# A change to a kernel

A Trainium2 kernel in raw Bass. Each change is traced through the code before it is run; then its result is given, and at the end why.

## The inputs

From the reference program:

~~~python
kernel_name = 'mk_vit_tower_cls_d1_tok_img256_r4_722f26'
~~~

The reference program's inputs, by name, type and shape:

~~~text
x: float32 [4, 64, 128, 64]
cls_tok: float32 [1, 1, 64]
L0_tok_W: float32 [64, 1152]
L0_attn_Wq: float32 [64, 64]
L0_attn_bq: float32 [64]
L0_attn_Wk: float32 [64, 64]
L0_attn_bk: float32 [64]
L0_attn_Wv: float32 [64, 64]
L0_attn_bv: float32 [64]
L0_attn_beta: float32 [2]
L0_ffn_Wg: float32 [64, 8]
L0_ffn_bg: float32 [8]
L0_ffn_W1: float32 [8, 64, 256]
L0_ffn_b1: float32 [8, 256]
L0_ffn_W2: float32 [8, 256, 64]
L0_ffn_b2: float32 [8, 64]
~~~

## The kernel

This version passes the check below. Parts that the changes do not touch are left out, as marked.

~~~python
from contextlib import ExitStack
import numpy as np
import concourse.bass as bass
from concourse import mybir
F32 = mybir.dt.float32
F16 = mybir.dt.float16
ALU = mybir.AluOpType
ACT = mybir.ActivationFunctionType
AX_X = mybir.AxisListType.X
B, C, T, V = 4, 64, 128, 64
PATCH, STRIDE = 16, 8
NP = T // STRIDE
NBLK = NP + 1
NF = 2 * (PATCH // 2 + 1)
D = 64
SEQ = V * NP
TILES = SEQ // 128
ALL = B * TILES + 1
CLS = B * SEQ
COLS = CLS + B
E, H = 8, 256
# ... lines 22 to 27 left out
XB = NBLK * 4 * V
OG = 128 // NF
OGROUPS = -(-64 // OG)
OBANK = 512 // (OG * PATCH)
def build(nc, x, cls_tok, wf, wqk, wv, beta, wg, bg, w1, b1, w2, b2,
          dft, ident, qtab, ktab, negmask, before, sel, out):
    ctx = ExitStack()
    with ctx:
        def sb(name, shape, dt=F32):
            return ctx.enter_context(nc.sbuf_tensor(name, shape, dt))
        def sem(name):
            return ctx.enter_context(nc.semaphore(name))
        xs = sb("xs", [128, B * XB])
        def later(first, n):
            assert first + n <= B * XB
            return xs[:, first:first + n]
        AD, AE = ALL * D, ALL * E * E
# ... lines 45 to 49 left out
        normed2 = later(own, AD).rearrange("p (t d) -> p t d", d=D)
# ... lines 51 to 53 left out
        esum = later(own + 2 * AD + 2 * AE, SEQ)
        eterm = later(own + 2 * AD + 2 * AE + SEQ, SEQ)
        ident32 = sb("ident32", [128, 128])
        ident16 = sb("ident16", [128, 128], F16)
        wf_sb = sb("wf_sb", [OG * NF, OGROUPS, 128])
        dft_sb = sb("dft_sb", [OG * NF, OG * PATCH])
        G = sb("G", [128, 4, 2, 64])
        parts = sb("parts", [128, SEQ])
        fold = sb("fold", [128, D])
# ... lines 63 to 103 left out
        sel_sb = sb("sel_sb", [128, E // 2, 128], F16)
        wgf = sb("wgf", [128, E])
        GA = sb("GA", [128, E], F16)
        GB = sb("GB", [128, E], F16)
        bg_sb = sb("bg_sb", [128, E])
        before_sb = sb("before_sb", [128, E * E])
        logits = sb("logits", [128, ALL, E])
        rank = sb("rank", [128, ALL, E])
        top = sb("top", [128, ALL])
        expd = sb("expd", [128, ALL, E])
        chosen = sb("chosen", [128, ALL, E])
        csum = sb("csum", [128, 2, ALL])
        weights = sb("weights", [128, ALL, E])
        weights16 = sb("weights16", [128, ALL, E], F16)
        hcls = sb("hcls", [128, HT, B])
        ocls = sb("ocls", [B, E, D])
        scls = sb("scls", [B, D])
        rcls = sb("rcls", [B, 1])
        ps = ctx.enter_context(nc.psum_tensor("ps", [128, 8, 512], F32))
# ... lines 123 to 128 stand in the diff
        proj_w_landed = sem("proj_w_landed")
        aug_landed = sem("aug_landed")
        ktab_landed = sem("ktab_landed")
        cls_landed = sem("cls_landed")
        ffn_w_landed = sem("ffn_w_landed")
        gate_w_landed = sem("gate_w_landed")
        stored = sem("stored")
        ones_set = sem("ones_set")
        consts_set = sem("consts_set")
        ident16_set = sem("ident16_set")
        emb_w_summed = sem("emb_w_summed")
        emb_w_ready = sem("emb_w_ready")
        qaug_scaled = sem("qaug_scaled")
        qaug_split = sem("qaug_split")
        qaug_ready = sem("qaug_ready")
        w1_hi = sem("w1_hi")
        w1_lo = sem("w1_lo")
        emb_done = sem("emb_done")
        parts_copied = sem("parts_copied")
# ... lines 148 to 160 left out
        hi_again = sem("hi_again")
        q_hi = sem("q_hi")
        q_lo = sem("q_lo")
        k_hi = sem("k_hi")
        k_lo = sem("k_lo")
# ... lines 166 to 216 left out
        term_ready = sem("term_ready")
        sum_ready = sem("sum_ready")
# ... lines 219 to 229 left out
        PAIRS = E // 2
        def tile_count(c):
            return TILES if c < B else 1
        def tiles_of(c):
            return slice(c * TILES, c * TILES + tile_count(c))
        def tokens_of(c):
            return slice(c * SEQ, c * SEQ + 128 * tile_count(c))
        def wT_count(c):
            return SEQ if c < B else B
        def wT_cols(c):
            return slice(c * SEQ, c * SEQ + wT_count(c))
        GATE_PARTS = (slice(0, (B - 1) * TILES), slice((B - 1) * TILES, ALL))
        N2 = B + 1
        LAST_SIDE = ("class scores", "T0", "T1", "T2", "G0", "class sums")
        BEFORE = {2: ("S0",), 3: ("T4",), 4: ("S1",), 5: ("W2",), 6: ("S2",), 7: ("W4", "S3")}
        AFTER = {1: ("W0",), 2: ("T3",), 3: ("W1",), 4: ("G1",), 5: ("hidden",), 6: ("W3",), 7: ("outputs",)}
        def high(x):
            return Hh[x % 2][:, x // 2 % 4, :]
        def low(x):
            return Hl[x % 2][:, x // 2 % 4, :]
        def tile_at(x):
# ... lines 251 to 266 stand in the diff
                    sp.wait_ge(x_landed[b - 1], 64)
                    sp.sem_inc(x_ready, 1)
            sp.wait_ge(x_landed[B - 1], 64)
            sp.sem_inc(x_ready, 1)
            for b in range(B):
                sp.dma_start(KA[64:128, b * SEQ:(b + 1) * SEQ], ktab[:, 0:SEQ]).then_inc(ktab_landed, 16)
            sp.dma_start(KA[64:128, CLS:COLS], ktab[:, SEQ:SEQ + B]).then_inc(ktab_landed, 16)
            w1_d = w1.rearrange("e d h -> d e h")
            for g in range(2):
                sp.dma_start(w1f[64 * g:64 * g + 64, 0:E * H].rearrange("p (e h) -> p e h", e=E), w1_d).then_inc(ffn_w_landed, 16)
            sp.dma_start(w2_sb[:, :, :], w2.rearrange("e (j p) d -> p (e j) d", p=128)).then_inc(ffn_w_landed, 16)
            sp.dma_start(b1_sb[:, :], b1).then_inc(ffn_w_landed, 16)
            sp.wait_ge(b2_cleared, 1)
            for g in range(2):
                sp.dma_start(b2f[32 * g:32 * g + E, :], b2).then_inc(b2_landed, 16)
            sp.dma_start(sel_sb[:, :, :], sel.rearrange("p (a m) -> p a m", m=128)).then_inc(ffn_w_landed, 16)
            for g in range(2):
                sp.dma_start(wgf[64 * g:64 * g + 64, :], wg).then_inc(gate_w_landed, 16)
            sp.dma_start(bg_sb[:, :], bg.rearrange("(a e) -> a e", a=1).broadcast_to([128, E])).then_inc(gate_w_landed, 16)
            sp.dma_start(before_sb[:, :], before.broadcast_to([128, E * E])).then_inc(gate_w_landed, 16)
            with sp.Fori(0, B - 1) as b:
                sp.wait_ge(tokens_done, b + 1)
                sp.dma_start(out[bass.ds(b, 1), 1:SEQ + 1, :].rearrange("a (i p) d -> p (a i) d", p=128),
                             h_tok[:, bass.ds(b * TILES, TILES), :]).then_inc(stored, 16)
            for k in range(2):
                sp.wait_ge(tokens_done, B + k)
                sp.dma_start(out[B - 1, 1 + 512 * k:513 + 512 * k, :].rearrange("(i p) d -> p i d", p=128),
                             h_tok[:, (B - 1) * TILES + 4 * k:(B - 1) * TILES + 4 * k + 4, :]).then_inc(stored, 16)
# ... lines 295 to 301 stand in the diff
            act.dma_start(h_tok[0:B, B * TILES, :], cls_tok[0].broadcast_to([B, D])).then_inc(cls_landed, 16)
            act.dma_start(wqk_sb[:, :], wqk).then_inc(proj_w_landed, 16)
            act.dma_start(wv_sb[:, :], wv).then_inc(proj_w_landed, 16)
# ... lines 305 to 310 stand in the diff
            def copy_parts(b, first):
                act.wait_ge(emb_done, b + 1)
                if not first:
                    act.wait_ge(tok_done, b)
                for a in range(2):
                    rows = slice(64 * a, 64 * a + 64)
                    by_patch = banks(0, 3)[rows, V * a:V * (a + NP)].rearrange("p (n v) -> p v n", v=V)
                    nc.scalar.activation(parts[rows, :].rearrange("p (v n) -> p v n", n=NP), by_patch, ACT.Copy).then_inc(parts_copied, 1)
            def project_hi(k, cols, n):
                act.wait_ge(qk_done, k + 1)
                nc.scalar.activation(QB[0:64, cols], banks(6, 2)[0:64, 0:n], ACT.Copy, scale=QSCALE).then_inc(q_hi, 1)
                nc.scalar.activation(KB[64:128, cols], banks(6, 2)[64:128, 0:n], ACT.Copy).then_inc(k_hi, 1)
            square(0, B, 1)
            copy_parts(0, True)
            project_hi(0, slice(CLS, COLS), B)
            square(1, 128, TILES)
            with act.Fori(0, B - 1) as b:
                copy_parts(b + 1, False)
                project_hi(b + 1, bass.ds(b * SEQ, SEQ), SEQ)
                square(b + 2, 128, TILES)
            project_hi(B, slice((B - 1) * SEQ, B * SEQ), SEQ)
            act.wait_ge(ffn_w_landed, 80)
            nc.scalar.activation(WA[:, :], w1f[:, 0:E * H], ACT.Copy, scale=WSCALE).then_inc(w1_hi, 1)
            act.wait_ge(tok_done, B)
            nc.scalar.activation(W2A, w2_sb[:, :, :], ACT.Copy, scale=WSCALE).then_inc(w2_hi, 1)
            act.wait_ge(gate_w_landed, 64)
            nc.scalar.activation(GA[:, :], wgf[:, :], ACT.Copy, scale=WSCALE).then_inc(w1_hi, 1)
            act.wait_ge(b2_landed, 32)
            nc.scalar.activation(B2A[:, :], b2f[:, :], ACT.Copy).then_inc(b2_hi, 1)
            def row_of_maxima(b):
                for k in range(2):
                    act.wait_ge(side_full[k], side(b, 10, k))
                    nc.scalar.activation(QA[64:65, bass.ds(b * SEQ + 512 * k, 512)], ps[64:65, 6 + k, :],
                                         ACT.Copy).then_inc(side_free[k], 1)
            def exponentials(b, last=False):
                for t in range(TILES):
# ... lines 347 to 356 left out
                    if t == 2 and not (isinstance(b, int) and b == 0):
                        square(N2 + b - 1, 128, TILES)
                    if last and 1 <= t <= len(LAST_SIDE):
                        beside(LAST_SIDE[t - 1])
            def beside(what):
# ... lines 362 to 367 left out
                elif what[0] == "T":
                    c = int(what[1])
                    act.wait_ge(n2_T, c + 1)
                    nc.scalar.activation(FA[0:64, tokens_of(c)], banks(6, 2)[0:64, 0:128 * tile_count(c)], ACT.Copy).then_inc(f_hi, 1)
                elif what == "G1":
                    gate_exponentials(1)
                elif what[0] == "W":
# ... lines 375 to 377 left out
                    nc.scalar.activation(wT[0:64, wT_cols(c)], banks(6, 2)[0:64, 0:wT_count(c)], ACT.Copy).then_inc(wT_copied, 1)
                elif what[0] == "S":
                    copy_spread(0, int(what[1]))
                elif what == "hidden":
                    act.wait_ge(hcls_biased, 1)
                    nc.scalar.activation(hcls[:, :, :], hcls[:, :, :], ACT.Gelu).then_inc(hcls_gelu, 1)
            def copy_spread(b, p):
                act.wait_ge(spread_done, b * PAIRS + p + 1)
                if not (isinstance(b, int) and b == 0 and p < 2):
                    act.wait_ge(term_ready, 2 * (b * PAIRS + p - 1))
                nc.scalar.activation(wspread[:, p % 2, :], banks(6, 2), ACT.Copy, scale=1.0 / WSCALE).then_inc(spread_copied, 1)
# ... lines 389 to 408 left out
            def experts(b, first=False, last=False):
                for u in range(HT // 2):
                    for x in (2 * u + 2, 2 * u + 3):
                        if x < HT or not last:
                            gelu(b, x)
                    if first:
                        for what in BEFORE.get(u, ()) + AFTER.get(u, ()):
                            beside(what)
                    elif u % 2 == 1:
                        copy_spread(b, u // 2)
            gelu(0, 0)
            gelu(0, 1)
            square(N2 + B - 1, 128, TILES + 1)
            experts(0, first=True)
            with act.Fori(1, B - 1) as b:
                experts(b)
            experts(B - 1, last=True)
            act.wait_ge(ocls_step, 4)
            act.dma_start(out[:, 0, :], h_tok[0:B, B * TILES, :]).then_inc(stored, 16)
        @block.vector
# ... lines 429 to 450 stand in the diff
            nc.vector.tensor_copy(qhi[96:128, :], qtab_sb[96:128, :]).then_inc(qaug_split, 1)
            dve.wait_ge(qaug_split, 1)
            nc.vector.scalar_tensor_tensor(QA[96:128, 0:SEQ], qhi[96:128, 0:SEQ], qcol[96:128, 1:2],
                                           qtab_sb[96:128, 0:SEQ], ALU.mult, ALU.add).then_inc(qaug_ready, 1)
            nc.vector.scalar_tensor_tensor(QA[96:128, CLS:COLS], qhi[96:128, SEQ:SEQ + B], qcol[96:128, 1:2],
                                           qtab_sb[96:128, SEQ:SEQ + B], ALU.mult, ALU.add).then_inc(qaug_ready, 1)
            dve.wait_ge(qaug_ready, 1)
            for b in range(1, B):
                nc.vector.tensor_copy(QA[96:128, b * SEQ:(b + 1) * SEQ], QA[96:128, 0:SEQ]).then_inc(qaug_ready, 1)
            def spread(a, shape):
                return a.unsqueeze(2).broadcast_to(shape)
            def norm_centre(k, src, rows, tiles):
                r, s = slice(0, rows), slice(0, tiles)
                nc.vector.tensor_reduce(stats[r, 0, s], src, AX_X, ALU.add).then_inc(ln_sum, 1)
                dve.wait_ge(ln_sum, k + 1)
                nc.vector.tensor_scalar(stats[r, 1, s], stats[r, 0, s], 1.0 / D, None, ALU.mult).then_inc(ln_mean, 1)
                dve.wait_ge(ln_mean, k + 1)
                nc.vector.tensor_tensor(centred[r, s, :], src, spread(stats[r, 1, s], [rows, tiles, D]), ALU.subtract).then_inc(ln_centred, 1)
            def norm_variance(k, rows, tiles):
                r, s = slice(0, rows), slice(0, tiles)
                dve.wait_ge(ln_squared, k + 1)
                nc.vector.tensor_reduce(stats[r, 2, s], squares[r, s, :], AX_X, ALU.add).then_inc(ln_sumsq, 1)
                dve.wait_ge(ln_sumsq, k + 1)
                nc.vector.tensor_scalar(stats[r, 3, s], stats[r, 2, s], 1.0 / D, EPS, ALU.mult, ALU.add).then_inc(ln_var, 1)
            def norm_scale(k, rows, tiles, to=None):
                r, s = slice(0, rows), slice(0, tiles)
                dve.wait_ge(ln_rstd, k + 1)
                nc.vector.tensor_tensor(normed[r, s, 0, :] if to is None else to, centred[r, s, :], spread(stats[r, 4, s], [rows, tiles, D]), ALU.mult).then_inc(ln_done, 1)
            def take_transposed(k, n):
                dve.wait_ge(norm_T, k + 1)
                nc.vector.tensor_copy(xT[0:D, 0:n], banks(4, 2)[0:D, 0:n]).then_inc(xT_copied, 1)
            def project_low_queries(k, cols, n):
                dve.wait_ge(q_hi, k + 1)
                nc.vector.tensor_copy(QA[0:64, cols], QB[0:64, cols]).then_inc(hi_again, 1)
                nc.vector.scalar_tensor_tensor(QB[64:128, cols], banks(6, 2)[0:64, 0:n], QSCALE, QB[0:64, cols],
                                               ALU.mult, ALU.subtract).then_inc(q_lo, 1)
            def project_low_keys(k, cols, n):
                dve.wait_ge(k_hi, k + 1)
                nc.vector.tensor_copy(KA[0:64, cols], KB[64:128, cols]).then_inc(hi_again, 1)
                nc.vector.tensor_tensor(KB[0:64, cols], banks(6, 2)[64:128, 0:n], KB[64:128, cols], ALU.subtract).then_inc(k_lo, 1)
# ... lines 491 to 501 left out
                tokens = h_tok[:, bass.ds(b * TILES, TILES), :]
                nc.vector.tensor_copy(tokens, ps[:, 3, :].rearrange("p (t d) -> p t d", d=D)).then_inc(tok_copied, 1)
                apart(dve)
                dve.wait_ge(tok_copied, b + 1)
                norm_centre(b + 1, tokens, 128, TILES)
            for free in (v_copied, q_lo, k_lo):
                dve.sem_inc(free, 1)
            dve.wait_ge(cls_landed, 16)
            norm_centre(0, h_tok[0:B, B * TILES:ALL, :], B, 1)
            norm_variance(0, B, 1)
            norm_scale(0, B, 1)
            take_transposed(0, B)
            project_lo(0, slice(CLS, COLS), B)
            dve.wait_ge(v_done, 1)
            nc.vector.tensor_copy(Vc[:, 0:D], ps[0:1, 4, 0:D]).then_inc(v_copied, 1)
            dve.sem_inc(v_hi, 1)
            take_tokens(0)
            norm_variance(1, 128, TILES)
            norm_scale(1, 128, TILES)
# ... lines 521 to 530 stand in the diff
                nc.vector.tensor_copy(mpart[:, :, 2], ps[:, 0, 0:TILES]).then_inc(mcls_max, 1)
                nc.vector.tensor_copy(mcls[:, 2:3], ps[0:1, 0, TILES:TILES + 1]).then_inc(first_free, 1)
                dve.wait_ge(first_full, 2)
                nc.vector.tensor_reduce(mcls[:, 0:2], ps[0:1, 2:4, :], AX_X, ALU.max).then_inc(first_free, 1)
            def first_maxima(first, last):
# ... lines 536 to 547 stand in the diff
                dve.wait_ge(mcls_ready, b)
                dve.wait_ge(side_full[0], side(b, 0, 0))
                nc.vector.tensor_copy(mpart[:, :, 2], ps[:, 6, 0:TILES]).then_inc(mcls_max, 1)
                nc.vector.tensor_copy(mcls[:, 2:3], ps[0:1, 6, TILES:TILES + 1]).then_inc(side_free[0], 1)
                for k in range(2):
                    dve.wait_ge(side_full[k], side(b, 1, k))
                    nc.vector.tensor_reduce(mcls[:, k:k + 1], ps[0:1, 6 + k, :], AX_X, ALU.max).then_inc(side_free[k], 1)
            def tile_maxima(b, first, last):
                for i in range(first, last):
                    for k in range(2):
                        dve.wait_ge(side_full[k], side(b, 2 + i, k))
                        nc.vector.tensor_reduce(mpart[:, i, k:k + 1], ps[:, 6 + k, :], AX_X, ALU.max).then_inc(side_free[k], 1)
            def all_maxima(b):
                if isinstance(b, int) and b == 0:
                    dve.wait_ge(first_free, TILES + 2)
                else:
                    for k in range(2):
                        dve.wait_ge(side_free[k], side(b, 9, k))
                nc.vector.tensor_reduce(mneg[:, :], mpart[:, :, :], AX_X, ALU.max, negate=True).then_inc(m_ready, 1)
                nc.vector.tensor_reduce(QA[64:65, bass.ds(CLS + b, 1)], mcls[:, 0:3], AX_X, ALU.max, negate=True).then_inc(mcls_ready, 1)
            def second_centre(c):
                apart(dve)
                dve.wait_ge(attn_added, c + 2)
                norm_centre(N2 + c, h_tok[:, bass.ds(c * TILES, TILES), :], 128, TILES)
            def second_scale(c):
                norm_scale(N2 + c, 128, TILES, normed2[:, bass.ds(c * TILES, TILES), :])
# ... lines 574 to 588 left out
            def gate_ranks(q):
# ... lines 590 to 594 left out
                step(q, 1, nc.vector.scalar_tensor_tensor(lg, ps[:, 6, E * s.start:E * s.stop].rearrange("p (t e) -> p t e", e=E), 1.0 / WSCALE,
                                                          bg_sb[:, :].unsqueeze(1).broadcast_to([128, n, E]), ALU.mult, ALU.add))
# ... lines 597 to 602 left out
                step(q, 6, nc.vector.scalar_tensor_tensor(flat(diff), flat(diff), 0.0, flat(equal), ALU.is_gt, ALU.add))
            def gate_weights(q):
                s = GATE_PARTS[q]
                n = s.stop - s.start
                step(q, 7, nc.vector.tensor_reduce(rank[:, s, :], diff[:, s, :, :], AX_X, ALU.add))
                dve.wait_ge(gate_exp, q + 1)
                step(q, 8, nc.vector.scalar_tensor_tensor(chosen[:, s, :], rank[:, s, :], 2.0, expd[:, s, :], ALU.is_lt, ALU.mult))
                step(q, 9, nc.vector.tensor_reduce(csum[:, 0, s], chosen[:, s, :], AX_X, ALU.add))
# ... lines 611 to 615 left out
            def split(b, x):
                dve.wait_ge(gelu_done, b * HT + x + 1)
                if not (isinstance(b, int) and b == 0 and x < 8):
                    before = x // 2 - 4
                    if before % 2 == 0:
                        dve.wait_ge(first_done, b * PAIRS + before // 2 + 1)
                    else:
                        dve.wait_ge(pair_done, b * PAIRS + before // 2 + 1)
# ... lines 624 to 644 left out
            with dve.Fori(1, B - 1) as b:
# ... lines 646 to 649 left out
                norm_variance(N2 + b - 1, 128, TILES)
# ... lines 651 to 656 left out
            second_centre(c)
            norm_variance(N2 + c, 128, TILES)
            dve.wait_ge(cq_exp, 3)
            nc.vector.tensor_tensor(diagonal(Pzl), Pz32[:, :].rearrange("p (b t) -> p b t", b=B), diagonal(Pzh), ALU.subtract).then_inc(cq_split, 1)
            norm_low(0)
            second_scale(c)
            for c in range(1, B - 1):
                norm_low(c)
            dve.wait_ge(wcur_cleared, 1)
            gate_ranks(0)
            mine = h_tok[0:B, B * TILES, :]
            dve.wait_ge(cq_acc, 1)
            nc.vector.reciprocal(rcls[:, :], ps[0:B, 7, D:D + 1]).then_inc(cq_recip, 1)
            dve.wait_ge(cq_recip, 1)
            nc.vector.scalar_tensor_tensor(mine, ps[0:B, 7, 0:D], rcls[:, :], mine, ALU.mult, ALU.add).then_inc(cq_added, 1)
            normalise(B - 1)
            dve.wait_ge(attn_added, B + 1)
            dve.wait_ge(cq_added, 1)
            norm_centre(N2 + B - 1, h_tok[:, (B - 1) * TILES:ALL, :], 128, TILES + 1)
# ... lines 676 to 683 stand in the diff
                dve.wait_ge(fold_done, b + 1)
                nc.vector.tensor_tensor(tokens, ps[:, 6, :].rearrange("p (t d) -> p t d", d=D), tokens, ALU.add).then_inc(tokens_done, 1)
            def beside(what):
                if what[0] == "T":
                    norm_low(int(what[1]))
                elif what == "G1":
                    gate_ranks(1)
                elif what == "hidden":
                    gate_weights(1)
                    dve.wait_ge(hcls_done, 1)
                    nc.vector.scalar_tensor_tensor(hcls[:, :, :], ps[:, 6, 0:HT * B].rearrange("p (n c) -> p n c", c=B), 1.0 / WSCALE,
                                                   b1_sb[:, :].unsqueeze(2).broadcast_to([128, HT, B]), ALU.mult, ALU.add).then_inc(hcls_biased, 1)
                elif what == "outputs":
                    dve.wait_ge(ocls_done, 1)
                    nc.vector.tensor_tensor(ocls[:, :, :], ps[0:B, 7, :].rearrange("p (e d) -> p e d", d=D),
                                            weights[0:B, B * TILES, :].unsqueeze(2).broadcast_to([B, E, D]), ALU.mult).then_inc(ocls_step, 1)
                    nc.vector.tensor_tensor(mine, ps[0:B, 6, 0:D], mine, ALU.add).then_inc(ocls_step, 1)
                    dve.wait_ge(ocls_step, 2)
                    nc.vector.tensor_reduce(scls[:, :], ocls[:, :, :].rearrange("p e d -> p d e"), AX_X, ALU.add).then_inc(ocls_step, 1)
                    dve.wait_ge(ocls_step, 3)
                    nc.vector.tensor_tensor(mine, mine, scls[:, :], ALU.add).then_inc(ocls_step, 1)
            def term(b, p):
                dve.wait_ge(spread_copied, b * PAIRS + p + 1)
                dve.wait_ge(pair_done, b * PAIRS + p + 1)
                if p > 0 and not (isinstance(b, int) and b == 0 and p == 1):
                    dve.wait_ge(sum_ready, b * (PAIRS - 1) + p - 1)
                for k in range(2):
                    half = slice(512 * k, 512 * k + 512)
                    nc.vector.tensor_tensor((eterm if p else esum)[:, half], ps[:, 4 + k, :], wspread[:, p % 2, half], ALU.mult).then_inc(term_ready, 1)
            def experts(b, first=False, last=False):
                for u in range(HT // 2):
                    more = u < HT // 2 - 1 or not last
                    if more:
                        split(b, 2 * u + 2)
                    if u == 0 and not first:
# ... lines 719 to 726 stand in the diff
                    elif u == 1:
                        add_tokens(b - 1)
            experts(0, first=True)
            with dve.Fori(1, B - 1) as b:
                experts(b)
            experts(B - 1, last=True)
            p = PAIRS - 1
            dve.wait_ge(spread_copied, B * PAIRS)
            dve.wait_ge(pair_done, B * PAIRS)
            dve.wait_ge(sum_ready, B * p - 1)
            for k in range(2):
                half = slice(512 * k, 512 * k + 512)
                nc.vector.tensor_tensor(eterm[:, half], ps[:, 4 + k, :], wspread[:, p % 2, half], ALU.mult).then_inc(term_ready, 1)
                dve.wait_ge(term_ready, 2 * B * PAIRS - 1 + k)
                nc.vector.tensor_tensor(esum[:, half], esum[:, half], eterm[:, half], ALU.add).then_inc(sum_ready, 1)
            for k in range(2):
                tokens = h_tok[:, (B - 1) * TILES + 4 * k:(B - 1) * TILES + 4 * k + 4, :]
                dve.wait_ge(fold_done, B + k)
                nc.vector.tensor_tensor(tokens, ps[:, 6 + k, 256 * k:256 * k + 256].rearrange("p (t d) -> p t d", d=D), tokens,
                                        ALU.add).then_inc(tokens_done, 1)
        @block.gpsimd
        def _(pool):
# ... lines 749 to 752 left out
            def rstd(k, rows, tiles):
                pool.wait_ge(ln_var, k + 1)
                r, s = slice(0, rows), slice(0, tiles)
                nc.gpsimd.tensor_tensor(stats[r, 4, s], stats[r, 3, s], half[r, s], ALU.pow).then_inc(ln_rstd, 1)
            pool.wait_ge(consts_set, 3)
            rstd(0, B, 1)
            with pool.Fori(1, B + 1) as k:
                rstd(k, 128, TILES)
            pool.sem_inc(attn_added, 1)
            def add_attention(b):
# ... lines 763 to 765 left out
                nc.gpsimd.tensor_tensor(tokens, tokens, attn[:, :, :], ALU.add).then_inc(attn_added, 1)
            def low_parts(b, first, last):
                for t in range(first, last):
                    pool.wait_ge(exp_done, b * TILES + t + 1 + SCORE_RING)
                    pool.wait_ge(lo_used, b * TILES + t + 1)
                    nc.gpsimd.tensor_tensor(Plo[:, t % PART_RING, :], P32[:, t % P_RING, :], Phi[:, t % PART_RING, :],
                                            ALU.subtract).then_inc(plo_done, 1)
            pool.sem_inc(plo_done, P_RING)
            low_parts(0, 0, TILES)
            add_attention(0)
            with pool.Fori(1, B) as b:
                low_parts(b, 0, 3)
                rstd(N2 + b - 1, 128, TILES)
                low_parts(b, 3, TILES)
                add_attention(b)
            def split_low(b, x):
                pool.wait_ge(h_hi, b * HT + x + 1)
                nc.gpsimd.tensor_tensor(low(x), hid[:, x % 4, :], high(x), ALU.subtract).then_inc(h_lo[0], 1)
            def add_term(b, p):
                pool.wait_ge(term_ready, 2 * (b * PAIRS + p + 1))
                nc.gpsimd.tensor_tensor(esum, esum, eterm, ALU.add).then_inc(sum_ready, 1)
            def experts(b, first=False, last=False):
# ... lines 788 to 799 stand in the diff
            experts(B - 1, last=True)
        @block.tensor
        def _(pe):
            pe.wait_ge(emb_w_landed, 32)
            for r in range(OGROUPS):
                at = OG * PATCH * (r % OBANK)
# ... lines 806 to 819 stand in the diff
                last.then_inc(emb_done, 1)
            def sum_halves(b, first):
                pe.wait_ge(parts_copied, 2 * (b + 1))
                if not first:
                    pe.wait_ge(tok_copied, b)
                for i in range(TILES):
                    last = nc.tensor.matmul(ps[:, 3, D * i:D * i + D], parts[:, 128 * i:128 * i + 128], fold[:, :], start=True, stop=True)
                last.then_inc(tok_done, 1)
            def transposed(k, tiles, rows):
                pe.wait_ge(ln_done, k + 1)
                pe.wait_ge(v_copied, k + 1)
                for i in range(tiles):
                    last = nc.tensor.transpose(banks(4, 2)[:, 128 * i:128 * i + rows], normed[0:rows, i, :, :].rearrange("p g d -> p (g d)"), ident32[0:rows, 0:rows])
                last.then_inc(norm_T, 1)
            def project_queries_keys(k, tiles, rows):
                n = rows * tiles
                pe.wait_ge(xT_copied, k + 1)
                pe.wait_ge(q_lo, k + 1)
                pe.wait_ge(k_lo, k + 1)
# ... lines 839 to 842 left out
            def project_values(k, tiles, rows):
                for i in range(tiles):
                    last = nc.tensor.matmul(ps[0:rows, 4, D * i:D * i + D], xT[:, i * 128:i * 128 + rows], wv_sb[:, :], start=True, stop=True)
                last.then_inc(v_done, 1)
            pe.wait_ge(emb_w_ready, 6)
            embed(0, True)
            pe.wait_ge(ident_landed, 16)
            pe.wait_ge(ident16_set, 2)
# ... lines 851 to 856 left out
            with pe.Fori(0, B - 1) as b:
                embed(b + 1, False, between=lambda: transposed(b + 1, TILES, 128))
                project_queries_keys(b + 1, TILES, 128)
                sum_halves(b + 1, False)
                project_values(b + 1, TILES, 128)
            def first_class_scores():
                pe.wait_ge(parts_copied, 2 * B)
                pe.wait_ge(tok_copied, B)
                for i in range(TILES):
                    nc.tensor.matmul(ps[:, 0, i:i + 1], QA[:, 128 * i:128 * i + 128], KA[:, CLS:CLS + 1], start=True, stop=True)
                nc.tensor.matmul(ps[0:1, 0, TILES:TILES + 1], QA[:, COLS - 1:COLS], KA[:, CLS:CLS + 1],
                                 start=True, stop=True).then_inc(first_full, 1)
                for k in range(2):
                    last = nc.tensor.matmul(ps[0:1, 2 + k, :], QA[:, COLS - 1:COLS], KA[:, 512 * k:512 * k + 512], start=True, stop=True)
                last.then_inc(first_full, 1)
            def first_scores_of_tiles(first, last):
                for i in range(first, last):
                    pe.wait_ge(first_free, i + 1)
                    for k in range(2):
# ... lines 876 to 894 stand in the diff
                before_it = side(b, turn, bank) - 1
                if not (isinstance(before_it, int) and before_it == 0):
                    pe.wait_ge(side_free[bank], before_it)
            def turn(b, n):
                if n == 0:
                    own(b, n, 0)
                    for i in range(TILES):
                        nc.tensor.matmul(ps[:, 6, i:i + 1], QA[:, cols(b, 128 * i, 128)], KA[:, CLS:CLS + 1], start=True, stop=True)
                    nc.tensor.matmul(ps[0:1, 6, TILES:TILES + 1], QA[:, COLS - 1:COLS], KA[:, CLS:CLS + 1],
                                     start=True, stop=True).then_inc(side_full[0], 1)
                elif n == 1:
                    for k in range(2):
                        own(b, n, k)
                        nc.tensor.matmul(ps[0:1, 6 + k, :], QA[:, COLS - 1:COLS], KA[:, cols(b, 512 * k, 512)],
                                         start=True, stop=True).then_inc(side_full[k], 1)
                elif n < 10:
                    for k in range(2):
                        own(b, n, k)
                        nc.tensor.matmul(ps[:, 6 + k, :], QA[:, cols(b, 128 * (n - 2), 128)], KA[:, cols(b, 512 * k, 512)],
                                         start=True, stop=True).then_inc(side_full[k], 1)
                elif n == 10:
                    pe.wait_ge(m_ready, b + 1)
                    for k in range(2):
                        own(b, n, k)
                        for i in range(4):
                            last = nc.tensor.matmul(ps[64:65, 6 + k, 128 * i:128 * i + 128], mneg[:, 4 * k + i:4 * k + i + 1],
                                                    ident16[:, :], start=True, stop=True)
# ... lines 922 to 985 left out
            def transposed_norm(c):
                pe.wait_ge(ln_done, N2 + min(c, B - 1) + 1)
                for i in range(tile_count(c)):
                    last = nc.tensor.transpose(banks(6, 2)[0:D, 128 * i:128 * i + 128], normed2[:, c * TILES + i, :], ident32[:, :])
# ... lines 990 to 997 left out
            def transposed_weights(c):
                pe.wait_ge(w_ready, 2 if c < B - 1 else 4)
                for i in range(tile_count(c)):
                    last = nc.tensor.transpose(banks(6, 2)[0:64, 128 * i:128 * i + 128],
                                               wcur[:, c * TILES + i, :, :].rearrange("p g e -> p (g e)"), ident32[:, :])
# ... lines 1003 to 1036 left out
            def taken(what):
                n = int(what[1]) if what[1].isdigit() else 0
                pe.wait_ge(*{"class scores": (cq_exp, 3), "class sums": (cq_added, 1), "hidden": (hcls_biased, 1), "T": (f_lo, n + 1),
                             "G": (gate_step, GATE_STEPS * n + 1), "W": (wT_copied, n + 1), "S": (spread_copied, n + 1)}[what if len(what) > 2 else what[0]])
            held = [None]
            def beside(what):
# ... lines 1043 to 1045 left out
                {"class scores": class_scores, "class sums": class_sums, "hidden": class_hidden, "outputs": class_outputs,
                 "T": lambda: transposed_norm(int(what[1])), "G": lambda: gate(int(what[1])), "W": lambda: transposed_weights(int(what[1])),
# ... lines 1048 to 1051 left out
            pe.wait_ge(q_lo, B + 2)
            pe.wait_ge(k_lo, B + 2)
            pe.wait_ge(hi_again, 2 * (B + 1))
# ... lines 1055 to 1071 left out
            def outputs(b, u):
# ... lines 1073 to 1076 left out
                for k in range(2):
                    if u % 2 == 0 and not (isinstance(b, int) and b == u == 0):
                        pe.wait_ge(term_ready, 2 * (b * PAIRS + u // 2 - 1) + k + 1)
# ... lines 1080 to 1092 left out
            def fold_sum(b, tiles=range(TILES), bank=6):
                for i in tiles:
                    to = ps[:, bank, D * i:D * i + D]
                    nc.tensor.matmul(to, esum[:, 128 * i:128 * i + 128], fold[:, :], start=True, stop=False)
                    nc.tensor.matmul(to, wT[:, cols(b, 128 * i, 128)], B2A[:, :], start=False, stop=False)
                    last = nc.tensor.matmul(to, wT[:, cols(b, 128 * i, 128)], B2B[:, :], start=False, stop=True)
                last.then_inc(fold_done, 1)
            def experts(b, first=False, last=False):
                for u in range(HT // 2):
# ... lines 1102 to 1104 left out
                    if first:
                        for what in BEFORE.get(u, ()):
                            beside(what)
                    elif u % 2 == 1:
                        p = u // 2
                        pe.wait_ge(spread_copied, b * PAIRS + p)
# ... lines 1111 to 1117 left out
                    elif not first:
                        outputs(b - 1, HT // 2 - 1)
                    if first:
                        for what in AFTER.get(u, ()):
                            beside(what)
                    elif u == 1:
                        pe.wait_ge(spread_copied, b * PAIRS + 1)
                        pe.wait_ge(sum_ready, b * (PAIRS - 1))
# ... lines 1126 to 1131 left out
            experts(0, first=True)
# ... lines 1133 to 1136 left out
            pe.wait_ge(spread_copied, B * PAIRS)
            for k in range(2):
                pe.wait_ge(sum_ready, B * (PAIRS - 1) + k)
                fold_sum(B - 1, range(4 * k, 4 * k + 4), 6 + k)
def _tables():
    f, p = np.arange(PATCH // 2 + 1)[:, None], np.arange(PATCH)[None, :]
    angle = 2 * np.pi * f * p / PATCH
    by_step = np.concatenate([np.cos(angle), -np.sin(angle)]) / np.sqrt(PATCH)
    one = by_step.reshape(NF, 2, 2, 4).transpose(0, 2, 1, 3).reshape(NF, PATCH)
    dft = np.kron(np.eye(OG), one)
# ... lines 1147 to 1157 left out
    before = (np.arange(E)[None, :] < np.arange(E)[:, None]).astype(np.float32).reshape(1, E * E)
# ... lines 1159 to 1164 left out
def kernel(x, cls_tok, L0_tok_W, L0_attn_Wq, L0_attn_bq, L0_attn_Wk, L0_attn_bk, L0_attn_Wv, L0_attn_bv, L0_attn_beta,
# ... lines 1166 to 1172 left out
    wf = np.zeros((OGROUPS * OG, NF, 2, C), w.dtype)
    wf[0:64] = w[:, :, None, :]
    beta = np.asarray(L0_attn_beta)
    zeros = np.zeros((20, 1), np.float32)
    arrays = {
        "x": x, "cls_tok": cls_tok,
        "wf": wf.reshape(OGROUPS, OG, NF, 2 * C).transpose(1, 2, 0, 3).reshape(OG * NF, OGROUPS * 2 * C),
# ... lines 1180 to 1194 left out
~~~

## The check

Each version is built for the chip and then run in the instruction-level simulator with its race detector on. The run must end, and the outputs must be finite and agree with the reference within bounds. A version can fail by a data race, a semaphore race, a deadlock, NaN or inf, wrong values, a read of memory that it has not written, or a refusal by the build. The simulator fills memory that was never written with NaN and refuses most reads of bytes that still belong to an earlier tile.

## Change 1, to the kernel above

~~~diff
--- before.py
+++ after.py
@@ -123,6 +123,7 @@
         def banks(first, count=1):
             return ps[:, first:first + count, :].rearrange("p b n -> p (b n)")
         x_landed = [sem(f"x_landed{b}") for b in range(B)]
+        x_ahead = sem("x_ahead")
         x_ready = sem("x_ready")
         emb_w_landed = sem("emb_w_landed")
         ident_landed = sem("ident_landed")
@@ -251,16 +252,28 @@
             return 2 * (2 * (x // 4) + x % 2) + x % 4 // 2
         def diagonal(t):
             return t[:, :].rearrange("p (b r) -> p b r", b=B)[:, :, 0:4 * TILES:4]
+        def g_part(k):
+            o = OG * OBANK * k
+            m = min(OG * OBANK, 64 - o)
+            return o, m, lambda h: ps[64 * h:64 * h + 64, k, 0:PATCH * m].rearrange("p (o h a q) -> p h q a o", h=2, a=2, q=4)[:, h]
+        G_PARTS = [g_part(k) for k in range(-(-OGROUPS // OBANK))]
         def apart(engine):
             engine.wait_ge(consts_set, 3)
         block = ctx.enter_context(nc.Block())
         @block.sync
         def _(sp):
+            sp.dma_start(wf_sb[:, :, :], wf.rearrange("p (r n) -> p r n", n=128)).then_inc(emb_w_landed, 16)
+            ahead = 512 // V
+            for h in range(2):
+                to = xs[64 * h:64 * h + 64, 0:ahead * 4 * V].rearrange("p (j n) -> p j n", n=4 * V)
+                src = x[0].rearrange("c (j h q) v -> h c j (q v)", h=2, q=4)[h]
+                sp.dma_start(to, src[:, 0:ahead, :]).then_inc(x_ahead, 16)
             for b in range(B):
                 for h in range(2):
                     to = xs[64 * h:64 * h + 64, b * XB:(b + 1) * XB].rearrange("p (j n) -> p j n", n=4 * V)
                     src = x[b].rearrange("c (j h q) v -> h c j (q v)", h=2, q=4)[h]
-                    sp.dma_start(to[:, 0:NP, :], src).then_inc(x_landed[b], 16)
+                    first = 0 if b else ahead
+                    sp.dma_start(to[:, first:NP, :], src[:, first:NP, :]).then_inc(x_landed[b], 16)
                     pad = to[:, NP, :].rearrange("p (q v) -> p q v", q=4)
                     sp.dma_start(pad, x[b, :, T - 1:T, :].broadcast_to([C, 4, V])).then_inc(x_landed[b], 16)
                 if b >= 1:
@@ -295,7 +308,6 @@
             sp.wait_ge(stored, 16 * (B + 2))
         @block.scalar
         def _(act):
-            act.dma_start(wf_sb[:, :, :], wf.rearrange("p (r n) -> p r n", n=128)).then_inc(emb_w_landed, 16)
             act.dma_start(dft_sb[:, :], dft).then_inc(emb_w_landed, 16)
             act.dma_start(ident32[:, :], ident).then_inc(ident_landed, 16)
             act.wait_ge(clstok_cleared, 1)
@@ -305,6 +317,9 @@
             act.dma_start(qtab_sb[96:128, :], qtab).then_inc(aug_landed, 16)
             act.dma_start(qcol[96:128, 0:1], beta).then_inc(aug_landed, 16)
             act.dma_start(qcol[96:128, 1:2], negmask).then_inc(aug_landed, 16)
+            act.wait_ge(emb_w_summed, 1)
+            for o, m, summed in G_PARTS:
+                nc.scalar.activation(G[64:128, :, :, o:o + m], summed(1), ACT.Copy).then_inc(emb_w_ready, 1)
             def square(k, rows, tiles):
                 act.wait_ge(ln_centred, k + 1)
                 nc.scalar.activation(squares[0:rows, 0:tiles, :], centred[0:rows, 0:tiles, :], ACT.Square).then_inc(ln_squared, 1)
@@ -429,22 +444,17 @@
         def _(dve):
             nc.vector.memset(h_tok[:, B * TILES, :], 0.0).then_inc(clstok_cleared, 1)
             nc.vector.memset(b2f[:, :], 0.0).then_inc(b2_cleared, 1)
-            dve.wait_ge(ident_landed, 16)
-            nc.vector.tensor_copy(ident16[:, :], ident32[:, :]).then_inc(ident16_set, 1)
-            nc.vector.tensor_tensor(fold[:, :], ident32[:, 0:D], ident32[:, D:2 * D], ALU.add).then_inc(ident16_set, 1)
             nc.vector.memset(xT[D:D + 1, :], 1.0).then_inc(ones_set, 1)
             nc.vector.memset(QA[64:96, :], 0.0).then_inc(ones_set, 1)
             nc.vector.memset(Vh[:, :, D:D + 1], 1.0).then_inc(ones_set, 1)
             nc.vector.memset(Vl[:, :, D:D + 1], 0.0).then_inc(ones_set, 1)
             nc.vector.memset(Vc[:, D:D + 1], 1.0).then_inc(ones_set, 1)
+            dve.wait_ge(ident_landed, 16)
+            nc.vector.tensor_copy(ident16[:, :], ident32[:, :]).then_inc(ident16_set, 1)
+            nc.vector.tensor_tensor(fold[:, :], ident32[:, 0:D], ident32[:, D:2 * D], ALU.add).then_inc(ident16_set, 1)
             dve.wait_ge(emb_w_summed, 1)
-            for k in range(-(-OGROUPS // OBANK)):
-                o = OG * OBANK * k
-                m = min(OG * OBANK, 64 - o)
-                for h in range(2):
-                    rows = slice(64 * h, 64 * h + 64)
-                    nc.vector.tensor_copy(G[rows, :, :, o:o + m], ps[rows, k, 0:PATCH * m].rearrange(
-                        "p (o h a q) -> p h q a o", h=2, a=2, q=4)[:, h]).then_inc(emb_w_ready, 1)
+            for o, m, summed in G_PARTS:
+                nc.vector.tensor_copy(G[0:64, :, :, o:o + m], summed(0)).then_inc(emb_w_ready, 1)
             dve.wait_ge(aug_landed, 48)
             nc.vector.tensor_scalar(qtab_sb[96:128, :], qtab_sb[96:128, :], qcol[96:128, 0:1], None, ALU.mult).then_inc(qaug_scaled, 1)
             dve.wait_ge(qaug_scaled, 1)
@@ -521,10 +531,10 @@
             with dve.Fori(0, B - 1) as b:
                 take_transposed(b + 1, SEQ)
                 take_tokens(b + 1)
+                norm_variance(b + 2, 128, TILES)
                 project_low_queries(b + 1, bass.ds(b * SEQ, SEQ), SEQ)
-                norm_variance(b + 2, 128, TILES)
+                norm_scale(b + 2, 128, TILES)
                 project_low_keys(b + 1, bass.ds(b * SEQ, SEQ), SEQ)
-                norm_scale(b + 2, 128, TILES)
                 take_values(b + 1, bass.ds(b * TILES, TILES))
             def first_class_maxima():
                 dve.wait_ge(first_full, 1)
@@ -536,12 +546,11 @@
                 for i in range(first, last):
                     dve.wait_ge(first_full, 3 + i)
                     nc.vector.tensor_reduce(mpart[:, i, 0:2], ps[:, 2 * (i % 2):2 * (i % 2) + 2, :], AX_X, ALU.max).then_inc(first_free, 1)
+            take_transposed(B, SEQ)
             first_class_maxima()
             first_maxima(0, 2)
-            take_transposed(B, SEQ)
-            first_maxima(2, 3)
             project_lo(B, slice((B - 1) * SEQ, B * SEQ), SEQ)
-            first_maxima(3, 4)
+            first_maxima(2, 4)
             take_values(B, slice((B - 1) * TILES, B * TILES))
             first_maxima(4, TILES)
             def class_maxima(b):
@@ -676,8 +685,6 @@
             split(0, 0)
             split(0, 1)
             gate_weights(0)
-            norm_variance(N2 + B - 1, 128, TILES + 1)
-            norm_scale(N2 + B - 1, 128, TILES + 1, normed2[:, (B - 1) * TILES:ALL, :])
             def add_tokens(b):
                 tokens = h_tok[:, bass.ds(b * TILES, TILES), :]
                 apart(dve)
@@ -719,8 +726,14 @@
                         term(b - 1, PAIRS - 1)
                     elif u > 0 and u % 2 == 0:
                         term(b, u // 2 - 1)
+                    if last and u == 6:
+                        dve.wait_ge(term_ready, 2 * (b * PAIRS + 3))
+                        nc.vector.tensor_tensor(esum, esum, eterm, ALU.add).then_inc(sum_ready, 1)
                     if more:
                         split(b, 2 * u + 3)
+                    if first and u == 0:
+                        norm_variance(N2 + B - 1, 128, TILES + 1)
+                        norm_scale(N2 + B - 1, 128, TILES + 1, normed2[:, (B - 1) * TILES:ALL, :])
                     if first:
                         for what in BEFORE.get(u, ()) + AFTER.get(u, ()):
                             beside(what)
@@ -788,12 +801,13 @@
                 for u in range(HT // 2):
                     if 2 * u + 2 < HT or not last:
                         split_low(b, 2 * u + 2)
+                    if first and u == 0:
+                        rstd(N2 + B - 1, 128, TILES + 1)
                     if u == 0 and not first:
                         add_term(b - 1, PAIRS - 1)
-                    elif u >= 4 and u % 2 == 0:
+                    elif u >= 4 and u % 2 == 0 and not (last and u == 6):
                         add_term(b, u // 2 - 1)
             split_low(0, 0)
-            rstd(N2 + B - 1, 128, TILES + 1)
             experts(0, first=True)
             with pool.Fori(1, B - 1) as b:
                 experts(b)
@@ -806,14 +820,18 @@
                 last = nc.tensor.matmul(ps[:, r // OBANK, at:at + OG * PATCH], wf_sb[:, r, :], dft_sb[:, :], start=True, stop=True)
             last.then_inc(emb_w_summed, 1)
             def embed(b, first, between=None):
-                pe.wait_ge(x_ready, b + 1)
-                if not first:
+                if first:
+                    pe.wait_ge(x_ahead, 32)
+                else:
+                    pe.wait_ge(x_ready, b + 1)
                     pe.wait_ge(parts_copied, 2 * b)
                 blocks = xs[:, bass.ds(b * XB, XB)].rearrange("p (j q v) -> p j q v", q=4, v=V)
                 for c, j0 in enumerate(range(0, NBLK, 8)):
                     j1 = min(j0 + 8, NBLK)
+                    if first and c == 1:
+                        pe.wait_ge(x_ready, b + 1)
                     for q in range(4):
-                        if between and (c, q) == (1, 2):
+                        if between and (c, q) == (1, 3):
                             between()
                         last = nc.tensor.matmul(ps[:, c, 0:V * (j1 - j0)], G[:, q, :, :].rearrange("p a o -> p (a o)"),
                                                 blocks[:, j0:j1, q, :], start=(q == 0), stop=(q == 3))
@@ -876,19 +894,16 @@
                         ins = nc.tensor.matmul(ps[:, 2 * (i % 2) + k, :], QA[:, 128 * i:128 * i + 128], KA[:, 512 * k:512 * k + 512],
                                                start=True, stop=True)
                     ins.then_inc(first_full, 1)
-            pe.wait_ge(q_lo, B + 1)
-            pe.wait_ge(k_lo, B + 1)
-            pe.wait_ge(hi_again, 2 * B)
+            pe.wait_ge(hi_again, 4)
             pe.wait_ge(qaug_ready, B + 1)
             pe.wait_ge(ktab_landed, 16 * (B + 1))
             first_class_scores()
-            first_scores_of_tiles(0, 2)
             transposed(B, TILES, 128)
-            first_scores_of_tiles(2, 3)
+            first_scores_of_tiles(0, 1)
             project_queries_keys(B, TILES, 128)
-            first_scores_of_tiles(3, 4)
+            first_scores_of_tiles(1, 2)
             project_values(B, TILES, 128)
-            first_scores_of_tiles(4, TILES)
+            first_scores_of_tiles(2, TILES)
             def cols(b, t, n):
                 return bass.ds(b * SEQ + t, n)
             def own(b, turn, bank):
~~~

### Trace

1. Hunks in order.
- New semaphore `x_ahead`; helper `G_PARTS` (PSUM banks 0..2, `G`).
- SP now issues the `wf_sb` load (`emb_w_landed`) and loads blocks 0..7 of batch 0 under `x_ahead`; the batch 0 main load starts at block 8.
- ACT loses the `wf_sb` load and gains the copies into `G[64:128]` (`emb_w_ready`).
- DVE: the `ident16`/`fold` pair moves after the memsets; it copies only `G[0:64]`.
- DVE loop: `norm_variance` and `norm_scale` move around the low projections.
- DVE tail: `take_transposed(B)` goes first; the `first_maxima` ranges change.
- DVE: the last norm moves into `experts(0)`, u = 0. DVE takes the pair 2 sum of the last batch (`sum_ready`).
- Pool: `rstd(N2+B-1)` moves; the u = 6 `add_term` of the last batch is dropped.
- PE: `embed` waits are split and `between` moves to (1, 3); the waits before `first_class_scores` become `hi_again, 4`; the order of scores and projections changes.

2. Input split. `ahead = 512 // V` = 8, with NP 16 and NBLK 17. The ahead loads fill `xs` columns 0..2047 of both halves. The main loads of batch 0 fill blocks 8..15, and the pad fills block 16. Are all bytes present before each read? For c = 0, `embed(0)` reads blocks 0..7 after `pe.wait_ge(x_ahead, 32)`, the full total of two DMAs. For c = 1 it reads blocks 8..15 after `x_ready` 1, which SP raises after `x_landed[0]` reaches 64 (four DMAs). c = 2 reads the pad, behind the same wait. The Trainium skill warns that partial counts on a shared DMA semaphore prove nothing; 32 and 64 are the full totals here. The same holds for `emb_w_landed`: one DMA from SP and one from ACT, with a wait of 32. Slices `to[:, 8:16]` and `src[:, 8:16]` have equal shape.

3. `G` split. OG = 7, OGROUPS = 10, OBANK = 4, so there are three parts: (0,28), (28,28), (56,8). ACT adds 3 to `emb_w_ready` and DVE 3; PE waits for 6, the total. `g_part` binds k, o, m per call, so the lambdas do not share a late value. The result of `[:, h]` is [64, 4, 2, m], matching `G[64:128, :, :, o:o + m]`; ACT may read PSUM and write SBUF. Can ACT and DVE collide in bank k? ACT reads partitions 64..127 and DVE 0..63, which are different quadrants, and the Trainium skill's PSUM page states that different quadrants of one bank run clean. The embed matmuls that overwrite banks 0..2 stand after `pe.wait_ge(emb_w_ready, 6)`.
Could ACT block anyone by waiting on `emb_w_summed`? Its table and identity loads are issued above it, and PE needs only the two weight loads. `clstok_cleared` is DVE's first instruction. No cycle.

4. DVE start. `ident_landed` no longer gates the five memsets; `ident16` and `fold` stay before the `emb_w_summed` wait. PE waits `ident16_set, 2` after `embed(0)`, so the later issue delays nothing that DVE itself needs.

5. DVE loop, first trip b = 0. `take_transposed(1)`, then `take_tokens(1)` runs `norm_centre(2)`, giving `ln_centred` 3. `norm_variance(2)` waits `ln_squared` 3 from ACT `square(2)`, which stands after `project_hi(1)`. Does `project_hi(1)` need anything that DVE now does later? It waits only `qk_done` 2; PE's `project_queries_keys(1)` needs `xT_copied` 2, `q_lo` 2 and `k_lo` 2, where one is preset and one comes from `project_lo(0)`. All precede. Pool `rstd` needs `ln_var` only. For b = 2 the same with indices 4, `ln_squared` 5, `q_lo` 4. `normed` is rewritten by `norm_scale(b + 2)` after DVE saw `norm_T` b+2, so the previous transposes have read it. `centred` is next rewritten in the following trip, behind its `norm_T` wait, which PE's transposes meet only after waiting for `ln_done` from `norm_scale`.

6. `between` at (1, 3): transposes write banks 4 and 5 while the bank 1 group is open. Zero regions are per bank, so the open group keeps its bits.

7. Reduced wait `hi_again, 4`. What does `first_class_scores` read? `QA` batch 0, `QA` column COLS-1, `KA` column CLS and `KA` batch 0. `hi_again` rises on one engine in the order q0, k0, q1, k1; projection 0 covers the class columns and projection 1 batch 0. The body of `project_lo` is left out, but the total `2 * (B + 1)` that PE waits later agrees with two per projection. Rows 96..127 follow from `qaug_ready` 5 and `KA` rows 64..127 from `ktab_landed`. Rows 64..95 are memset ahead of these on DVE. `QB` and `KB` are not read. The dropped `q_lo`/`k_lo` waits of B+1 are made again in `project_queries_keys(B)` before banks 6 and 7 are written. Banks 0, 2, 3 are guarded by `parts_copied` 8 and `tok_copied` 4.

8. New tail, both queues by hand. PE: class scores (`first_full` 2), `transposed(4)` needing `ln_done` 5 and `v_copied` 5 (preset 1, class 1, three loop trips). DVE meets `norm_T` 5, copies xT, then the class maxima raise `first_free` to 2. PE tile 0 waits `first_free` 1 and writes banks 0, 1, after bank 0 was read. `project_queries_keys(4)` needs `xT_copied` 5. Tile 1 waits 2, after banks 2, 3 were read. `project_values(4)` writes bank 4, already emptied by the xT copy. Tile 2 waits 3. DVE: maxima 0, 1 (`first_full` 3, 4), `project_lo(4)` on `q_hi` from ACT, maxima 2, 3 (5, 6), values, maxima 4..7. PE never waits for a maximum that DVE places behind a product PE has yet to issue. No deadlock. Concurrent low projections write batch 2 and batch 3 columns of `QA`/`KA`, disjoint from the batch 0 reads.

9. Moved last norm, k = 8. ACT `square(8)` stands before `experts(0)` and needs `ln_centred` 9, issued before the splits. DVE at u = 0: `split(0,2)`, `split(0,3)`, then `norm_variance`. Pool: `split_low(0,2)` on `h_hi` 3, then `rstd(8)` on `ln_var` 9. The splits need `gelu_done` 3 and 4; ACT has no item beside u = 0, and the first printed PE use of `ln_done` 9 is T3 after u = 2. PE's hidden matmul lines are left out; the printed side work gives them no use for k = 8 earlier. `gate_weights(0)` writes none of `stats` or `centred`.

10. Pair 2 of the last batch, b = 3. At u = 6, `term(3, 2)` waits `sum_ready` 3*3 + 1 = 10: nine from earlier batches plus Pool's pair 1. Pool is thus done with `esum` and `eterm`. The new add waits `term_ready` 30, the count after term 15, covering its own queue's write of `eterm`, and makes `sum_ready` 11. Could DVE's increment stand in for a Pool one? It cannot fire before 10 is reached. The closing block waits 11 before rewriting `eterm`, then gives 12 and 13 for PE. Pool's guard `not (last and u == 6)` drops exactly that one add. Both inputs start in partition 0.

11. Weighing. No fault was found. The riskiest access is the earlier read of `QA`/`KA` by `first_class_scores`, closed by `pe.wait_ge(hi_again, 4)` together with `qaug_ready`. The second is the shared `sum_ready`, closed by the wait for 10 in `term`. The forecast is a pass, with remaining doubt in the left-out PE expert lines.

Verdict before the run: it passes the check (chance of passing: 90 in 100).

### Result

The version passed the check.

## Why change 1 passed

A near version deadlocked:

~~~text
DeadlockException: Deadlock detected!
simulate(): machine quiescent with 27 timeline(s) still parked — deadlock:
  core 0 I-1543: parked on SemWait { wait: SyncWait { sync_type: semaphore, id: 158, ant_name: Some("exp_done"), wait_mode: sem_ge_imm, wait_value: Some(3), wait_reg: None }, receive_overhead_ns: 8 }
  core 0 I-186: parked on SemWait { wait: SyncWait { sync_type: semaphore, id: 139, ant_name: Some("qk_done"), wait_mode: sem_ge_imm, wait_value: Some(5), wait_reg: None }, receive_overhead_ns: 8 }
[cut]
~~~

From that version to this one:

~~~diff
--- before.py
+++ after.py
@@ -899,8 +899,8 @@
             pe.wait_ge(ktab_landed, 16 * (B + 1))
             first_class_scores()
+            transposed(B, TILES, 128)
             first_scores_of_tiles(0, 1)
-            transposed(B, TILES, 128)
+            project_queries_keys(B, TILES, 128)
             first_scores_of_tiles(1, 2)
-            project_queries_keys(B, TILES, 128)
             project_values(B, TILES, 128)
             first_scores_of_tiles(2, TILES)
~~~

The order most easily broken is the tail of the token phase, where PE and DVE wait on each other. DVE now runs `take_transposed(B, SEQ)` first, which waits `norm_T` 5. Only then does `first_class_maxima()` raise `first_free`, to 1 after bank 0 and to 2 after banks 2 and 3. PE issues `transposed(B, TILES, 128)` before `first_scores_of_tiles(0, 1)`, so `norm_T` 5 needs no maximum from that tail.

The near version put `first_scores_of_tiles(0, 1)` first. Tile 0 waits `first_free` 1, DVE waits `norm_T` 5, and PE cannot reach the transposes: a cycle. `project_queries_keys(B, ...)` is then never issued, which fits the message's park on `qk_done` 5, the wait of ACT's `project_hi(B, ...)`. The `exp_done` 3 park is likely Pool's `low_parts`, downstream. The PE and DVE parks are in the cut part, so the pair is read from the code.

The rest follows: tile 1 waits `first_free` 2 and tile 2 waits 3, and DVE meets `first_full` 3 and 4 before `project_lo(B, ...)`. The rule comes from the code: an in-order queue must not place what the other awaits behind a blocking wait that the other can meet only after its own wait is met.

On a chip. No chip run of this version is shown, and a pass in the simulator leaves that open.

The trace in hindsight. Step 8 decided it: both queues were run by hand, and its finding that PE never waits for a maximum placed behind a product it has yet to issue is what the near version violates. Step 11 ranked the `hi_again` read as riskiest, while the near version failed at step 8's order. Step 7 leaned on the left-out `project_lo`, step 8 on the left-out `take_values`, and step 9 on partly left-out `gate_weights` and the hidden-matmul lines; the pass settles these for the simulator only. Step 10 recounts well: 9, 10, 11, then 12 and 13.

To carry over. When work is reordered on two in-order engines that exchange full and free semaphores, run both queues together and check that each blocking wait's producer is not queued behind a wait for something that the waiting engine issues only later.
